# A change to a kernel

A Trainium2 kernel in Tile. Each change is traced through the code before it is run; then its result is given, and at the end why.

## The inputs

From the reference program:

~~~python
kernel_name = 'mk_seq_preln_d2_jaxref_r8_d6b3ec'
~~~

The reference program's inputs, by name, type and shape:

~~~text
L0_attn_x: float32 [2, 1024, 128]
L0_attn_Wq: float32 [16, 64, 128]
L0_attn_bq: float32 [16, 64]
L0_attn_Wk: float32 [16, 64, 128]
L0_attn_bk: float32 [16, 64]
L0_attn_Wv: float32 [16, 64, 128]
L0_attn_bv: float32 [16, 64]
L0_attn_proj: float32 [1024, 128]
L0_ffn_W: float32 [128, 128]
L0_ffn_Wp: float32 [32, 128]
L0_ffn_bp: float32 [32]
L0_ffn_sim: float32 [32, 4]
L0_ffn_temp: float32 [1]
L0_ffn_Wd0: float32 [1, 128]
L0_ffn_Wu0: float32 [128, 1]
L0_ffn_Wd1: float32 [2, 128]
L0_ffn_Wu1: float32 [128, 2]
L0_ffn_Wd2: float32 [4, 128]
L0_ffn_Wu2: float32 [128, 4]
L0_ffn_Wd3: float32 [8, 128]
L0_ffn_Wu3: float32 [128, 8]
L1_attn_W_k: float32 [128, 128]
L1_attn_W_v: float32 [128, 128]
L1_attn_W_o: float32 [128, 128]
L1_ffn_Wr1: float32 [128, 32]
L1_ffn_br1: float32 [32]
L1_ffn_Wr2: float32 [32, 8]
L1_ffn_br2: float32 [8]
L1_ffn_Ws1: float32 [128, 512]
L1_ffn_bs1: float32 [512]
L1_ffn_Ws2: float32 [512, 128]
L1_ffn_bs2: float32 [128]
L1_ffn_We1: float32 [8, 128, 512]
L1_ffn_be1: float32 [8, 512]
L1_ffn_We2: float32 [8, 512, 128]
L1_ffn_be2: float32 [8, 128]
~~~

## The kernel

This version passes the check below. Parts that the changes do not touch are left out, as marked.

~~~python
import math
from contextlib import ExitStack, contextmanager
import concourse.bass as bass
import concourse.tile as tile
from concourse import mybir
from concourse.masks import make_identity
from concourse._compat import with_exitstack
FP = mybir.dt.float32
AF = mybir.ActivationFunctionType
ALU = mybir.AluOpType
AX = mybir.AxisListType
P = 128
EPS = 1e-5
NEG = -1e30
@with_exitstack
def two_layers(ctx: ExitStack, tc: tile.TileContext, a: dict, out: bass.AP):
    nc = tc.nc
    V, S, G, T = nc.vector, nc.scalar, nc.gpsimd, nc.tensor
    B, SEQ, D = a["L0_attn_x"].shape
    H, DH, _ = a["L0_attn_Wq"].shape
    NC = H * DH // P
    NB = SEQ // P
    NT = B * NB
    TOK = B * SEQ
    NG = TOK // 512
    ranks = [a[f"L0_ffn_Wd{i}"].shape[0] for i in range(4)]
    roff = [sum(ranks[:i]) for i in range(4)]
    NR = sum(ranks)
    NP = a["L0_ffn_Wp"].shape[0]
    H1, DK = 16, 8
    NE, _, I = a["L1_ffn_We1"].shape
    NF = I // P
    NH = a["L1_ffn_Wr1"].shape[1]
    const = ctx.enter_context(tc.tile_pool(name="const", bufs=1))
    xnp = ctx.enter_context(tc.tile_pool(name="xnp", bufs=2))
    work = ctx.enter_context(tc.tile_pool(name="work", bufs=3))
    small = ctx.enter_context(tc.tile_pool(name="small", bufs=4))
    banks = {}
    @contextmanager
    def dealt(waits="pool", **tags):
        assert sum(n * size for n, size in tags.values()) == 8
        with tc.tile_pool(name="ps", bufs=1, space=bass.MemoryType.PSUM, reuse_waits=waits) as pool:
            banks.update(pool=pool, tags=tags)
            yield
    def bank(tag):
        n, size = banks["tags"][tag]
        return banks["pool"].tile([P, size, 512], FP, tag=tag, name=f"{tag}p", bufs=n)
    def big():
        return bank("big")
    def tr():
        return bank("tr").rearrange("p o (j q) -> p (o j) q", q=P)
    def acc():
        return bank("acc").rearrange("p o (j q) -> p (o j) q", q=P)
    def mm(o, lhsT, rhs, start=True, stop=True):
        T.matmul(o, lhsT=lhsT, rhs=rhs, start=start, stop=stop)
    def bcast(ap, axis, shape):
        return ap.unsqueeze(axis).to_broadcast(list(shape))
    x = const.tile([P, NT, D], FP, name="x")
# ... lines 59 to 62 left out
    ident = const.tile([P, P], FP, name="ident")
    make_identity(nc, ident)
    NS = (2 * SEQ + NE * (P - 1)) // P
    dram = ctx.enter_context(tc.tile_pool(name="dram", bufs=1, space=bass.MemoryType.DRAM))
    rows = [dram.tile([SEQ, D], FP, name=f"rows{b}") for b in range(B)]
    given = [dram.tile([NS * P, D], FP, name=f"given{b}") for b in range(B)]
    def rsqrt_parts(y, v, least, op):
        c = small.tile(list(v.shape), FP, tag="rsq", name="rsq")
        def bound():
            V.tensor_scalar(c, v, least, None, op)
        def guess():
            S.activation(y, c, AF.Ln)
            S.activation(y, y, AF.Exp, scale=-0.5)
        def refine():
            V.tensor_tensor(c, c, y, ALU.mult)
            V.tensor_tensor(c, c, y, ALU.mult)
            V.tensor_scalar(c, c, -0.5, 1.5, ALU.mult, ALU.add)
            V.tensor_tensor(y, y, c, ALU.mult)
        return bound, guess, refine
    def rsqrt(*of):
        for part in rsqrt_parts(*of):
            part()
    def layernorm_T():
        xnT = xnp.tile([P, TOK], FP, tag="xnT", name="xnT")
        for g in range(NG):
            mv = small.tile([P, 4, 2], FP, tag="mv", name="mv")
            for j in range(4):
                st = small.tile([P, V.BN_STATS_DIM], FP, tag="st", name="st")
                V.bn_stats(st, x[:, 4 * g + j, :])
                V.bn_aggr(mv[:, j, :], st)
            rstd = small.tile([P, 4], FP, tag="rstd", name="rstd")
            rsqrt(rstd, mv[:, :, 1], EPS, ALU.add)
            t = tr()
            for j in range(4):
                xn = work.tile([P, D], FP, tag="xn", name="xn")
# ... lines 98 to 104 left out
    def transposed(dst, src):
        n, m = src.shape
        t = tr()
        T.transpose(t[:m, 0, :n], src, ident[:n, :n])
        V.tensor_copy(dst, t[:m, 0, :n])
    wkT = const.tile([P, D], FP, name="wkT")
    m2 = const.tile([P, D], FP, name="m2")
    iota = const.tile([P, 1, NE], FP, name="iota")
    for e in range(NE):
        G.memset(iota[:, :, e : e + 1], float(NE - e))
    wr1 = const.tile([P, NH], FP, name="wr1")
    br1 = const.tile([NH, 1], FP, name="br1")
    wr2 = const.tile([NH, NE], FP, name="wr2")
    br2 = const.tile([P, 1, NE], FP, name="br2")
    be1 = const.tile([P, (NE + 1) * NF], FP, name="be1")
    be2 = const.tile([NE + 1, D], FP, name="be2")
    NQ = H1 // 4
    side_of = const.tile([P, 4], FP, name="side_of")
    pre = ExitStack()
    pp0 = pre.enter_context(tc.tile_pool(name="pre", bufs=1, side="right"))
    own = [pp0.tile([P, NB, H1, 32], FP, name="own0")]
    lT, rT = [[pp0.tile([P, SEQ], FP, name=f"{k}T0{g}") for g in range(2)] for k in "lr"]
    lT, rT = [lT], [rT]
    flat = lambda side, part: side.rearrange("p n h k -> p (n h) k")[:, :, part]
    def fill(side, eng):
        eng.memset(flat(side, slice(DK + 2, 32)), 0.0)
        eng.memset(flat(side, slice(DK + 2, DK + 3)), 1.0)
    def prepare(b, c, one, on, scratch):
        n = b * NB + 4 * c
        L = own[b][:, 4 * c : 4 * c + 4]
        w = {}
        def rows():
            qp = one()
            for j in range(4):
                mm(qp[:, j, :], xn2T[:, bass.ts(n + j, P)], wkT)
            q3 = qp.rearrange("p j (h k) -> p (j h) k", k=DK)
            (S.copy if on is S else V.tensor_copy)(flat(L, slice(0, DK)), q3)
            w["sq"] = scratch()
            G.tensor_tensor(w["sq"], flat(L, slice(0, DK)), flat(L, slice(0, DK)), ALU.mult)
        def squares():
            nsq = small.tile([P, 4 * H1], FP, tag="nsq", name="nsq", bufs=1)
            V.tensor_reduce(nsq, w["sq"], AX.X, ALU.add, negate=True)
            V.tensor_copy(flat(L, slice(DK, DK + 2)), bcast(nsq, 2, [P, 4 * H1, 2]))
        def turn(g, one=one, on=on):
            t = one()
            for j in range(4):
                T.transpose(t[:, j, :], L[:, j, 4 * g : 4 * g + 4, :].rearrange("p h k -> p (h k)"), ident)
            t = t.rearrange("p j q -> p (j q)")
            for k, dst in enumerate((lT[b][g], rT[b][g])):
                dst = dst[:, c * 512 : (c + 1) * 512]
                by, plus = side_of[:, 2 * k : 2 * k + 1], side_of[:, 2 * k + 1 : 2 * k + 2]
                if on is S:
                    S.activation(dst, t, AF.Identity, bias=plus, scale=by)
                else:
                    V.tensor_scalar(dst, t, by, plus, ALU.mult, ALU.add)
        return rows, squares, lambda *of: lambda: turn(*of)
    mid = ctx.enter_context(ExitStack())
    side = mid.enter_context(tc.tile_pool(name="side", bufs=1))
    W = NR + 4 + NP
    wall = side.tile([P, D + W], FP, name="wall")
    brow = side.tile([P, 1, W], FP, name="brow")
    wu = side.tile([P, 2, D], FP, name="wu")
    G.memset(wu, 0.0)
    downs = [side.tile([P, P], FP, name=f"down{i}") for i in range(2)]
# ... lines 169 to 171 left out
    with ExitStack() as l0:
        wp = l0.enter_context(tc.tile_pool(name="l0w", bufs=1))
        wqkvT = wp.tile([P, 3, H * DH], FP, name="wqkvT")
        RH = SEQ // H
        M2 = H // 2
        assert 2 * DH == P and 2 * RH == P and NC == NB and NB == 8
        proj = wp.tile([P, M2, D], FP, name="proj")
        bz = wp.tile([P, H], FP, name="bz")
        bqk = wp.tile([P, 2 * NC], FP, name="bqk")
        mask = wp.tile([P, SEQ], FP, name="mask")
# ... lines 182 to 188 left out
        qkv = l0.enter_context(tc.tile_pool(name="qkv", bufs=3))
        zp = l0.enter_context(tc.tile_pool(name="zp", bufs=3))
        early = l0.enter_context(ExitStack())
        early.enter_context(dealt(big=(2, 2), tr=(2, 1), acc=(2, 1)))
        stage = early.enter_context(tc.tile_pool(name="stage", bufs=1))
        nat = []
        for i, k in enumerate("qkv"):
            w = stage.tile([P, NC, D], FP, name=f"nat_{k}")
# ... lines 197 to 201 left out
        bnat = stage.tile([2 * NC, P], FP, name="bnat")
        for i, k in enumerate("qk"):
            nc.gpsimd.dma_start(
                bnat[i * NC : (i + 1) * NC, :],
                a[f"L0_attn_b{k}"].rearrange("(c two) d -> c (two d)", two=2),
            )
        vnat = stage.tile([H, 2, DH], FP, name="vnat")
# ... lines 209 to 216 left out
        for k, src in names.items():
            raw[k] = stage.tile(list(src.shape), FP, name=f"raw_{k}")
            nc.gpsimd.dma_start(raw[k], src)
        raw["wd"] = stage.tile([NR, D], FP, name="raw_wd")
        raw["wu"] = stage.tile([P, P], FP, name="raw_wu")
# ... lines 222 to 229 left out
        simI = stage.tile([NP, 4 + NP], FP, name="simI")
        nc.gpsimd.dma_start(simI[:, :4], a["L0_ffn_sim"])
        bp = stage.tile([NP, 1], FP, name="bp")
        nc.gpsimd.dma_start(bp, a["L0_ffn_bp"].unsqueeze(1))
        temp = stage.tile([P, 1], FP, name="temp")
# ... lines 235 to 239 left out
        raw["be1"] = stage.tile([(NE + 1) * NF, P], FP, name="raw_be1")
# ... lines 241 to 245 left out
        xn2T = xnp.tile([P, TOK], FP, tag="xnT", name="xn2T")
        for i in range(3):
            for c0 in range(0, NC, 4):
                t = tr()
                for c in range(4):
# ... lines 251 to 253 left out
        def sides_of_rows():
            row = stage.tile([P, 4, 4, 32], FP, name="row")
            G.memset(row, 0.0)
            for k, part, value in (
                (0, slice(0, DK), 1.0), (0, slice(DK + 1, DK + 2), 1.0), (1, slice(DK, DK + 1), 1.0),
                (2, slice(0, DK), 2.0), (2, slice(DK, DK + 1), 1.0), (3, slice(DK + 1, DK + 2), 1.0),
            ):
                G.memset(row[:, k, :, part], value)
            row = row.rearrange("p k h j -> p k (h j)")
            G.tensor_tensor(row, row, bcast(ident, 1, [P, 4, P]), ALU.mult)
            V.tensor_reduce(side_of, row, AX.X, ALU.add)
        def small_weights():
# ... lines 266 to 276 left out
            sq = stage.tile([NP, 4], FP, name="simsq")
            V.tensor_tensor(sq, sim, sim, ALU.mult)
            ones = stage.tile([NP, P], FP, name="ones")
# ... lines 280 to 282 left out
            colscale = stage.tile([P, 4], FP, name="colscale")
            rsqrt(colscale, t[:, 0, :4], 1e-24, ALU.max)
            V.tensor_scalar(temp, temp, float(math.log(1.0 / 0.01)), None, ALU.min)
            S.activation(temp, temp, AF.Exp)
            V.tensor_scalar(colscale, colscale, temp, None, ALU.mult)
            t = tr()
            mm(t[:, 0, :4], raw["wp"], sim)
            V.tensor_tensor(wall[:, sc : sc + 4], t[:, 0, :4], colscale, ALU.mult)
            V.tensor_copy(simI[:, 4:], ident[:NP, :NP])
            V.tensor_scalar(ones, ones, bp, None, ALU.mult)
            t = tr()
            mm(t[:, 0, : 4 + NP], ones, simI)
# ... lines 295 to 297 left out
            wvT = stage.tile([P, D], FP, name="wvT")
            woT = stage.tile([P, D], FP, name="woT")
            transposed(wvT, raw["wv"])
            transposed(woT, raw["wo"])
            bd = stage.tile([P, D], FP, name="bd")
            t = tr()
            mm(t[:, 0, :], wvT, wkT)
            V.tensor_scalar(bd, t[:, 0, :], 1.0 / math.sqrt(DK), None, ALU.mult)
            bd3 = bd.rearrange("p (h k) -> p h k", k=DK)
            G.affine_select(
# ... lines 308 to 317 left out
        SC = 1.0 / math.sqrt(DH)
        def project(unit):
            b, c = divmod(unit["n"], NC)
            q = unit["q"] = qkv.tile([P, NB, 2, DH], FP, tag="q", name="q")
            k = unit["k"] = qkv.tile([P, SEQ], FP, tag="k", name="k")
            v = unit["v"] = qkv.tile([P, NB, P], FP, tag="v", name="v", bufs=4)
            cols = bass.ts(c, P)
            def heads(which, xs):
                t = acc().rearrange("p j q -> p (j q)")
                for hh in range(2):
                    hs = slice(hh * DH, (hh + 1) * DH)
                    mm(t[hs, :], wqkvT[:, which, c * P + hh * DH : c * P + (hh + 1) * DH], xs)
                return t
            def do_q(j, xs):
                t = heads(0, xs)
                S.activation(
                    q[:, 4 * j : 4 * j + 4].rearrange("p i r u -> p i u r"),
                    t.rearrange("p (i u r) -> p i u r", r=2, u=DH),
                    AF.Identity, bias=bqk[:, c : c + 1], scale=-SC,
                )
            def do_k(j, xs):
                t = heads(1, xs)
                V.tensor_scalar(k[:, bass.ts(j, 512)], t, bqk[:, NC + c : NC + c + 1], None, ALU.add)
            def do_v(j, xs):
                t = acc()
                for i in range(4):
                    for half in range(2):
                        hs = slice(half * DH, (half + 1) * DH)
                        mm(t[hs, i, :], xs[:, i * P + half * DH : i * P + (half + 1) * DH], wqkvT[:, 2, cols])
                S.copy(v[:, 4 * j : 4 * j + 4, :], t)
            out = []
            for f in (do_q, do_k, do_v):
                for j in range(SEQ // 512):
                    xs = xnT[:, b * SEQ + j * 512 : b * SEQ + (j + 1) * 512]
                    out.append(lambda f=f, j=j, xs=xs: f(j, xs))
            return out
        def scores(it):
            i, unit = it["i"], it["unit"]
            n = (i + 1) * P
            it["sc"] = [bank("sc").rearrange("p c q -> p (c q)")[:, :n] for hh in range(2)]
            for o in range(0, n, 512):
                w = min(512, n - o)
                for hh in range(2):
                    hs = slice(hh * DH, (hh + 1) * DH)
                    mm(
                        it["sc"][hh][:, o : o + w],
                        unit["q"][hs, i].rearrange("p r u -> p (r u)"), unit["k"][hs, o : o + w],
                    )
        def weigh(it):
            n = (it["i"] + 1) * P
            it["sum"] = small.tile([P, 2], FP, tag="sums", name="sums")
            it["p"] = []
            for hh in range(2):
                nmax = small.tile([P, 1], FP, tag="nmax", name="nmax")
                p = pp.tile([P, SEQ], FP, tag=f"p{hh}", name=f"p{hh}")
                V.tensor_tensor_reduce(
                    out=p[:, :n], in0=it["sc"][hh], in1=mask[:, SEQ - n :],
                    scale=1.0, scalar=-NEG, op0=ALU.add, op1=ALU.min, accum_out=nmax,
                )
                S.activation(
                    p[:, :n], p[:, :n], AF.Exp, bias=nmax, scale=-1.0,
                    accum_out=it["sum"][:, hh : hh + 1],
                )
                it["p"].append(p)
        def divide(it):
            n = (it["i"] + 1) * P
            r = small.tile([P, 2], FP, tag="rz", name="rz")
            V.reciprocal(r, it["sum"])
            for hh in range(2):
                p = it["p"][hh]
                G.tensor_scalar(p[:, :n], p[:, :n], r[:, hh : hh + 1], SC, ALU.mult, ALU.mult)
        def flip(it, *heads):
            i, g = it["i"], it["i"] // 2
            group = it["group"]
            for hh in heads:
                if i % 2 == 0:
                    group["pT", hh] = tp.tile(
                        [P, 2 * g + 2, 2, 2, DH], FP, tag=f"pT{g}{hh}", name=f"pT{g}{hh}"
                    )
            t = bank("flip").rearrange("p r (j u) -> p r j u", u=DH)
            for k, hh in enumerate(heads):
                it["t", hh] = t[:, :, 4 * k : 4 * k + i + 1, :]
                for j in range(i + 1):
                    for r in range(2):
                        rs = slice(r * DH, (r + 1) * DH)
                        T.transpose(it["t", hh][:, r, j, :], it["p"][hh][rs, bass.ts(j, P)], ident[rs, rs])
        def keep(it, hh):
            i = it["i"]
            copy = (V.tensor_copy, S.copy)[hh]
            copy(
                it["group"]["pT", hh][:, : i + 1, i % 2].rearrange("p j r u -> p r j u"), it["t", hh]
            )
        def attend(group):
            g, unit = group["g"], group["unit"]
            v = unit["v"]
            z = zs[:, 256 * (g // 2) : 256 * (g // 2) + 256]
            def head(hh):
                for j in range(2 * g + 2):
                    i0 = max(0, j - 2 * g)
                    for r in range(2):
                        mm(
                            z[r * DH : (r + 1) * DH, hh * P + i0 * DH : (hh + 1) * P],
                            v[:, j, hh * DH : (hh + 1) * DH],
                            group["pT", hh][:, j, i0:, r, :],
                            start=j == 0, stop=j == 2 * g + 1,
                        )
            def leave():
                zT, c = unit["zT"], unit["n"] % NC
                V.tensor_tensor(
                    zT[:, :, :, 16 * g : 16 * g + 16].rearrange("p m h q -> p h q m"),
                    z.rearrange("p (h q m) -> p h q m", h=2, m=M2),
                    bz[:, 2 * c : 2 * c + 2].unsqueeze(2).unsqueeze(3).to_broadcast([P, 2, 16, M2]), ALU.add,
                )
                if g == 3:
                    ends.append(unit)
            if g < 2:
                return [lambda: (head(0), head(1), leave())]
            return [lambda: head(0), lambda: (head(1), leave())]
        def finish(unit):
            o2 = acc()
            n, zT = unit["n"], unit["zT"]
            for m in range(M2):
                for hh in range(2):
                    mm(
                        o2[hh * DH : (hh + 1) * DH, 0, :], zT[:, m, hh, :], proj[:, m, :],
                        start=m == 0, stop=m == M2 - 1,
                    )
            V.tensor_tensor(x[:, n, :], o2[:, 0, :], x[:, n, :], ALU.add)
        def measure(pair, j):
            st = small.tile([P, V.BN_STATS_DIM], FP, tag="st", name="st")
            V.bn_stats(st, x[:, pair["n0"] + j, :])
            V.bn_aggr(pair["mv"][:, j, :], st)
        def normed(pair, both):
            n0 = pair["n0"]
            def first():
                pair["mv"] = small.tile([P, 2, 2], FP, tag="mv2", name="mv2")
                measure(pair, 0)
            def start():
                measure(pair, 1)
                pair["rstd"] = small.tile([P, 2], FP, tag="rstd2", name="rstd2")
                pair["parts"] = rsqrt_parts(pair["rstd"], pair["mv"][:, :, 1], EPS, ALU.add)
                pair["parts"][0]()
            def guess():
                pair["parts"][1]()
            def end():
                pair["parts"][2]()
                xn = pair["xn"] = side.tile([P, 2, D], FP, tag="xn2", name="xn2", bufs=2)
                for j in range(2):
                    G.tensor_scalar(
                        xn[:, j, :], x[:, n0 + j, :], pair["mv"][:, j, 0:1], pair["rstd"][:, j : j + 1],
                        ALU.subtract, ALU.mult,
                    )
            return ([first] if both else []) + [start, guess, end]
        def turned(xs, dst):
            t = spare[0]()
            for j in range(xs.shape[1]):
                for half in range(2):
                    hs = slice(half * DH, (half + 1) * DH)
                    mm(t[hs, j, :], xs[:, j, hs], ident)
            spare[1](dst, t[:, : xs.shape[1], :].rearrange("p j q -> p (j q)"))
        def tokens(lhsT, rhs, n, tag):
            t = spare[0]().rearrange("p j q -> p (j q)").rearrange("p (t q) -> p t q", t=2)
            for j in range(2):
                for half in range(2):
                    hs = slice(half * DH, (half + 1) * DH)
                    mm(t[hs, j, :n], lhsT(j)[:, hs], rhs(j))
            o = side.tile([P, 2, n], FP, tag=tag, name=tag)
            spare[1](o, t[:, :, :n])
            return o
        s2 = [P, 2, 4]
        def feed_forward(n0):
            pair = {"n0": n0}
            pair["mv"] = small.tile([P, 2, 2], FP, tag="mv2", name="mv2")
            x2 = x[:, n0 : n0 + 2, :]
            def turn():
                xT = pair["xT"] = side.tile([P, 2 * P], FP, tag="xT", name="xT")
                turned(pair["xn"], xT)
            def project():
                pair["o"] = tokens(lambda j: pair["xT"][:, bass.ts(j, P)], lambda j: wall, D + W, "o")
            def split():
                o = pair["o"]
                G.tensor_tensor(x2, x2, o[:, :, :D], ALU.add)
                r = pair["r"] = side.tile([P, 2, W], FP, tag="r", name="r")
                G.tensor_tensor(r, o[:, :, D:], brow.to_broadcast([P, 2, W]), ALU.add)
                p2 = pair["p2"] = side.tile([P, 2, NP], FP, tag="p2", name="p2")
                G.tensor_tensor(p2, r[:, :, NR + 4 :], r[:, :, NR + 4 :], ALU.mult)
            def rank():
                red = pair["red"] = small.tile([P, 2], FP, tag="red2", name="red2")
                V.tensor_reduce(red, pair["p2"], AX.X, ALU.add)
                pair["norm"] = small.tile([P, 2], FP, tag="norm2", name="norm2")
                pair["parts"] = rsqrt_parts(pair["norm"], red, 1e-24, ALU.max)
                pair["parts"][0]()
            def guess_norm():
                pair["parts"][1]()
            def scale():
                pair["parts"][2]()
                lg = pair["lg"] = small.tile(s2, FP, tag="lg2", name="lg2")
                V.tensor_tensor(lg, pair["r"][:, :, NR : NR + 4], bcast(pair["norm"], 2, s2), ALU.mult)
            def order():
                lg = pair["lg"]
                top = small.tile([P, 2], FP, tag="top2", name="top2")
                hot = pair["hot"] = small.tile(s2, FP, tag="hot2", name="hot2")
                V.tensor_reduce(top, lg, AX.X, ALU.max)
                V.tensor_tensor(hot, lg, bcast(top, 2, s2), ALU.is_equal)
                V.tensor_tensor(lg, lg, bcast(top, 2, s2), ALU.subtract)
            def soften():
                S.activation(pair["lg"], pair["lg"], AF.Exp)
            def choose():
                red, hot, lg, r = pair["red"], pair["hot"], pair["lg"], pair["r"]
                V.tensor_tensor(hot, hot, iota[:, :, :4].to_broadcast(s2), ALU.mult)
                V.tensor_reduce(red, hot, AX.X, ALU.max)
                V.tensor_tensor(hot, hot, bcast(red, 2, s2), ALU.is_equal)
                V.tensor_tensor(hot, hot, lg, ALU.mult)
                V.tensor_reduce(red, lg, AX.X, ALU.add)
                V.reciprocal(red, red)
                V.tensor_tensor(hot, hot, bcast(red, 2, s2), ALU.mult)
            def weight():
                hot, r = pair["hot"], pair["r"]
                d = pair["d"] = downs[(n0 // 2) % 2]
                for e in range(4):
                    part = slice(roff[e], roff[e] + ranks[e])
                    V.tensor_tensor(
                        d.rearrange("p (t k) -> p t k", t=2)[:, :, part], r[:, :, part],
                        hot[:, :, e : e + 1].to_broadcast([P, 2, ranks[e]]), ALU.mult,
                    )
            def turn_down():
                dT = pair["dT"] = side.tile([P, P], FP, tag="dT", name="dT")
                turned(pair["d"].unsqueeze(1), dT)
            def up():
                pair["u"] = tokens(lambda j: pair["dT"], lambda j: wu[:, j, :], D, "u")
            def add():
                G.tensor_tensor(x2, x2, pair["u"], ALU.add)
            def turn_again():
                turned(pair["xn"], xn2T[:, n0 * P : (n0 + 2) * P])
            start, guess, end = normed(pair, False)
            first2, start2, guess2, end2 = normed(pair, True)
            plan = [
                (4, start), (5, guess), (6, end), (14, turn), (17, project), (17, split), (18, rank),
                (19, guess_norm), (20, scale), (22, order), (23, soften), (24, choose), (24, weight),
                (25, turn_down), (29, up), (29, add), (30, first2), (32, start2), (33, guess2), (34, end2),
                (37, turn_again),
            ]
            if n0 >= NT - 6:
                plan = [
                    (4, start), (5, guess), (6, end), (7, turn), (8, project), (8, split), (10, rank),
                    (11, guess_norm), (12, scale), (12, order), (13, soften), (14, choose), (14, weight),
                    (15, turn_down), (16, up), (16, add), (18, first2), (18, start2), (19, guess2), (20, end2),
                    (21, turn_again),
                ]
            if n0 >= NT - 4:
                plan = [(at - 2, f) for at, f in plan]
            firsts = (guess, turn, project, guess_norm, soften, turn_down, up, guess2, turn_again)
            return pair, [(at, f in firsts, f) for at, f in plan]
        def scratch():
            q = qkv.tile([P, NB, 2, DH], FP, tag="q", name="sq").rearrange("p i r u -> p (i r u)")
            return q[:, : 4 * H1 * DK].rearrange("p (n k) -> p n k", k=DK)
        def ahead():
            (rows0, squares0, turn0), (rows1, squares1, turn1) = [
                prepare(0, c, acc, S, scratch) for c in range(2)
            ]
            turns.extend([turn0, turn1])
            return [rows0, lambda: (squares0(), rows1()), lambda: (squares1(), turn0(0)())] + [
                turn1(0), turn0(1), turn1(1)
            ]
        units = [{"n": n} for n in range(B * NC)]
        for unit in units:
            groups = [{"g": g, "unit": unit} for g in range(NB // 2)]
            unit["items"] = [{"unit": unit, "group": groups[i // 2], "i": i} for i in range(NB)]
        items = []
        for n in range(-1, len(units)):
            for i in range(4):
                if n >= 0:
                    items.append(units[n]["items"][4 + i])
                if n + 1 < len(units):
                    items.append(units[n + 1]["items"][i])
        transposed(bz, vnat.rearrange("h r d -> h (r d)"))
        V.tensor_scalar(bz, bz, SC, None, ALU.mult)
        V.tensor_scalar(bqk[:, :NC], bqk[:, :NC], -SC, None, ALU.mult)
        small_weights()
        sides_of_rows()
        early.close()
        pp = l0.enter_context(tc.tile_pool(name="pp", bufs=3))
        tp = l0.enter_context(tc.tile_pool(name="tp", bufs=1))
        l0.enter_context(dealt(sc=(2, 2), flip=(1, 2), z=(1, 1), acc=(1, 1)))
        for piece in project(units[0]):
            piece()
        zs = bank("z")[:, 0, :]
        longs, shorts, later, ends = [], [], [], []
        LAG = 2
        order = {
            mybir.EngineType.PE, mybir.EngineType.DVE, mybir.EngineType.Activation, mybir.EngineType.Pool
        }
        l0.enter_context(tc.manual_schedule(engines=order))
        fill(own[0], G)
        n = 0
        events = {}
        turns = []
        pair = None
        while n < len(items) + LAG or longs or shorts or ends or later:
            it = items[n] if n < len(items) else None
            old = items[n - LAG] if LAG <= n < len(items) + LAG else None
            now = events.pop(n, [])
            if it and it["i"] == 0:
                u = it["unit"]["n"]
                it["unit"]["zT"] = zp.tile([P, M2, 2, RH], FP, tag="zT", name="zT")
                later += project(units[u + 1]) if u + 1 < len(units) else ahead()
            both = old and old["i"] < 4
            if old:
                flip(old, *range(1 + both))
                keep(old, 0)
            if 1 <= n <= len(items):
                divide(items[n - 1])
            if it:
                scores(it)
            if old:
                if not both:
                    flip(old, 1)
                keep(old, 1)
            for first, f in now:
                if first:
                    f()
            if it:
                weigh(it)
            for first, f in now:
                if not first:
                    f()
            if shorts and (not it or it["i"] >= 4):
                shorts.pop(0)()
            if longs and (not it or it["i"] < 4 or it["unit"] is units[-1]):
                longs.pop(0)()
            if ends and (not it or it["i"] == 2 or it["unit"] is units[-1]):
                unit = ends.pop(0)
                finish(unit)
                if unit["n"] % 2 == 0:
                    pair, plan = feed_forward(unit["n"])
                    events.setdefault(n + 6, []).append((False, lambda pair=pair: measure(pair, 0)))
                else:
                    for at, first, f in plan:
                        events.setdefault(n + at, []).append((first, f))
            elif later and not (it and it["i"] == 5):
                later.pop(0)()
            if old and old["i"] % 2:
                (longs if old["i"] >= 4 else shorts).extend(attend(old["group"]))
            n += 1
    sides = [e for at in sorted(events) for e in sorted(events[at], key=lambda e: not e[0])]
    def first_max(hot, top, l, red, shape):
        V.tensor_reduce(top, l, AX.X, ALU.max)
        V.tensor_tensor(hot, l, bcast(top, 2, shape), ALU.is_equal)
        V.tensor_tensor(hot, hot, iota[:, :, : shape[2]].to_broadcast(shape), ALU.mult)
        V.tensor_reduce(red, hot, AX.X, ALU.max)
        V.tensor_tensor(hot, hot, bcast(red, 2, shape), ALU.is_equal)
    s8 = [P, NB, NE]
    xnT1 = []
    shared = {}
    def route(b, one, rp, cst):
        n0 = b * NB
        r = {}
        shared.setdefault("rp", rp)
        new = lambda k, shape, dt=FP: r.setdefault(k, rp.tile(shape, dt, name=f"{k}_{b}"))
        tokens = lambda c: slice((n0 + 4 * c) * P, (n0 + 4 * c + 4) * P)
        def stats(c):
            mv = r["mv"] if c else new("mv", [P, NB, 2])
            for j in range(4 * c, 4 * c + 4):
                st = small.tile([P, V.BN_STATS_DIM], FP, tag="st", name="st")
                V.bn_stats(st, x[:, n0 + j, :])
                V.bn_aggr(mv[:, j, :], st)
        def bound():
            new("rstd", [P, NB])
            r["parts"] = rsqrt_parts(r["rstd"], r["mv"][:, :, 1], EPS, ALU.add)
            r["parts"][0]()
        def guess():
            r["parts"][1]()
        def refine():
            r["parts"][2]()
            new("xn", [P, NB, D])
        def normal(c):
            for j in range(4 * c, 4 * c + 4):
                G.tensor_scalar(
                    r["xn"][:, j, :], x[:, n0 + j, :], r["mv"][:, j, 0:1], r["rstd"][:, j : j + 1],
                    ALU.subtract, ALU.mult,
                )
            nc.sync.dma_start(
                rows[b][4 * c * P : 4 * (c + 1) * P, :].rearrange("(j p) e -> p j e", p=P),
                r["xn"][:, 4 * c : 4 * c + 4, :],
            )
        def turn(c):
            if not xnT1:
                xnT1.append(xnp.tile([P, TOK], FP, tag="xnT", name="xnT1"))
            t = one()
            for j in range(4):
                T.transpose(t[:, j, :], r["xn"][:, 4 * c + j, :], ident)
            V.tensor_copy(xnT1[0][:, tokens(c)], t.rearrange("p j q -> p (j q)"))
        def hidden(c):
            t = one().rearrange("p j q -> p (j q)")
            mm(t[:NH, :], wr1, xnT1[0][:, tokens(c)])
            hT = r["hT"] = rp.tile([NH, 512], FP, tag="rh", name="rh", bufs=1)
            V.tensor_scalar(hT, t[:NH, :], br1, 0.0, ALU.add, ALU.max)
        def logits(c):
            t = one()
            lg = r["lg"] if c else new("lg", s8)
            for j in range(4):
                mm(t[:, j, :NE], r["hT"][:, bass.ts(j, P)], wr2)
            V.tensor_tensor(
                lg[:, 4 * c : 4 * c + 4, :], t[:, :, :NE], br2.to_broadcast([P, 4, NE]), ALU.add
            )
        def gates():
            lg, red = r["lg"], new("red", [P, NB])
            V.tensor_reduce(red, lg, AX.X, ALU.max)
            V.tensor_tensor(lg, lg, bcast(red, 2, s8), ALU.subtract)
        def soften():
            S.activation(r["lg"], r["lg"], AF.Exp)
        def divide():
            lg, red = r["lg"], r["red"]
            V.tensor_reduce(red, lg, AX.X, ALU.add)
            V.reciprocal(red, red)
            V.tensor_tensor(lg, lg, bcast(red, 2, s8), ALU.mult)
        def best():
            lg = r["lg"]
            first_max(new("hot0", s8), new("top0", [P, NB]), lg, r["red"], s8)
            V.scalar_tensor_tensor(
                lg.rearrange("p n e -> p (n e)"), r["hot0"].rearrange("p n e -> p (n e)"), -4.0,
                lg.rearrange("p n e -> p (n e)"), ALU.mult, ALU.add,
            )
        def second():
            first_max(new("hot1", s8), new("top1", [P, NB]), r["lg"], r["red"], s8)
            m = new("m", [P, NB + 1, NE])
            V.memset(m[:, NB:, :], 0.0)
            V.tensor_tensor(m[:, :NB, :], r["hot0"], r["hot1"], ALU.add)
        def rank():
            m = r["m"].rearrange("p n e -> p (n e)")
            t = one().rearrange("p j q -> p (j q)")[:, : (NB + 1) * NE]
            mm(t, cst["before"], m, stop=False)
            for s in range(1, NB + 1):
                mm(t[:, s * NE :], cst["ones"], m[:, : (NB + 1 - s) * NE], start=False, stop=s == NB)
            V.tensor_copy(new("rk", [P, NB + 1, NE]).rearrange("p n e -> p (n e)"), t)
        def place():
# ... lines 754 to 762 left out
            V.tensor_reduce(first, cmp, AX.X, ALU.add)
            V.tensor_scalar(nt, first, float(P), None, ALU.mult)
            V.tensor_tensor(rk[:, :NB, :], rk[:, :NB, :], bcast(nt, 1, s8), ALU.add)
        def slots():
            at = new("at", [P, 2, NB])
            for k in range(2):
                V.tensor_tensor(r["cmp"], r[f"hot{k}"], r["rk"][:, :NB, :], ALU.mult)
                V.tensor_reduce(at[:, k, :], r["cmp"], AX.X, ALU.add)
            V.tensor_copy(new("idx", [P, 2, NB], mybir.dt.int32), at)
        NC2 = 2 * NB
        def tiles():
            at = r["at"].rearrange("p k n -> p (k n)")
            ge = new("ge", [P, NC2, NS + 1])
            V.tensor_tensor(
                ge, bcast(at, 2, [P, NC2, NS + 1]), cst["edge"].to_broadcast([P, NC2, NS + 1]), ALU.is_ge
            )
            place = new("place", [P, NC2])
            V.tensor_reduce(place, ge, AX.X, ALU.add)
            V.tensor_scalar(place, place, -float(P), None, ALU.mult)
            V.tensor_tensor(place, place, at, ALU.add)
        def numbers():
            ge = r["ge"]
            V.tensor_tensor(ge[:, :, :NS], ge[:, :, :NS], ge[:, :, 1:], ALU.subtract)
            less = new("less", [P, NC2])
            V.tensor_tensor(less, cst["token"].rearrange("p k n -> p (k n)"), r["place"], ALU.subtract)
            V.tensor_tensor(ge[:, :, :NS], ge[:, :, :NS], bcast(less, 2, [P, NC2, NS]), ALU.mult)
            new("hot", [P, NC2, P])
        def mark(i0):
            for i in range(i0, i0 + 4):
                V.tensor_scalar(
                    r["hot"][:, i, :], cst["lane"], r["place"][:, i : i + 1], None, ALU.is_equal
                )
        def table():
            t = one().rearrange("p j q -> p (j q)")[:, :NS]
            for i in range(NC2):
                mm(t, r["hot"][:, i, :], r["ge"][:, i, :NS], start=i == 0, stop=i == NC2 - 1)
            V.tensor_scalar(
                new("from", [P, NS], mybir.dt.int32), t, cst["token"][:, 0, 0:1], float(P), ALU.add, ALU.add
            )
        def fetch(q):
            xs = r.setdefault("xs", {})[q] = shared["rp"].tile([P, 4, D], FP, tag="xs", name="xs", bufs=3)
            for j in range(min(4, NS - 4 * q)):
                G.indirect_dma_start(
                    out=xs[:, j, :], out_offset=None, in_=rows[b][:, :],
                    in_offset=bass.IndirectOffsetOnAxis(ap=r["from"][:, 4 * q + j : 4 * q + j + 1], axis=0),
                )
        r["fetch"] = fetch
        def owners():
            g = new("own", [1, NS, NE - 1])
            V.tensor_tensor(
                g, bcast(cst["edge"][:1, 0, :NS], 2, [1, NS, NE - 1]),
                bcast(r["nt"][:1, 1:], 1, [1, NS, NE - 1]), ALU.is_ge,
            )
            e = new("owner", [1, NS])
            V.tensor_reduce(e, g, AX.X, ALU.add)
            V.tensor_scalar(new("row", [1, NS], mybir.dt.int32), e, float(EW), None, ALU.mult)
        def differ():
            V.tensor_tensor(r["top1"], r["top1"], r["top0"], ALU.subtract)
        def soften_two():
            S.activation(r["top1"], r["top1"], AF.Exp, scale=0.5)
        def weights():
            a0, a1 = r["top0"], r["top1"]
            V.tensor_scalar(a0, a1, 1.0, None, ALU.add)
            V.reciprocal(a0, a0)
            V.tensor_tensor(a1, a1, a0, ALU.mult)
            w9 = new("w9", [P, NB, NE + 1])
            V.memset(w9[:, :, NE : NE + 1], 1.0)
            for k in range(2):
                V.tensor_tensor(r[f"hot{k}"], r[f"hot{k}"], bcast(r[f"top{k}"], 2, s8), ALU.mult)
            V.tensor_tensor(w9[:, :, :NE], r["hot0"], r["hot1"], ALU.add)
        def turn_weights(c):
            t = one()
            for j in range(4):
                T.transpose(t[: NE + 1, j, :], r["w9"][:, 4 * c + j, :], ident)
            V.tensor_copy(new(f"wt{c}", [NE + 1, 4, P]), t[: NE + 1])
        cut = lambda g, *of: [lambda c=c: g(c) for c in of]
        f = cut(stats, 0, 1) + [bound, guess, refine] + cut(normal, 0, 1)
        for c in range(2):
            f += [lambda c=c, g=g: g(c) for g in (turn, hidden, logits)]
        f += [gates, soften, divide, best, second, rank, place, slots, tiles, numbers]
        f += cut(mark, 0, 4, 8, 12) + [table, owners]
        f += [differ, soften_two, weights] + cut(turn_weights, 0, 1)
        return r, f
    spare[:] = tr, V.tensor_copy
    def aside():
        for _ in range(min(3, len(sides))):
            first, f = sides.pop(0)
            f()
            if first:
                return
    late = ctx.enter_context(tc.tile_pool(name="late", bufs=1))
    EW = I + NF * D + NF
    wx = late.tile([P, NE, EW], FP, name="wx")
    ws1 = late.tile([P, I], FP, name="ws1")
    ws2 = late.tile([P, NF, D], FP, name="ws2")
    cst = {
        k: late.tile(shape, FP, name=k) for k, shape in (
# ... lines 860 to 881 left out
    with ExitStack() as l1:
        lp = l1.enter_context(tc.tile_pool(name="l1", bufs=1))
        ep = l1.enter_context(tc.tile_pool(name="ep", bufs=3))
        own.append(lp.tile([P, NB, H1, 32], FP, name="own1"))
        fill(own[1], G)
        first = ExitStack()
        fq = first.enter_context(tc.tile_pool(name="first", bufs=1, side="right"))
        for k, sT in (("l", lT), ("r", rT)):
            sT[0] += [fq.tile([P, SEQ], FP, name=f"{k}T0{g}") for g in range(2, NQ)]
            sT.append([lp.tile([P, SEQ], FP, name=f"{k}T1{g}") for g in range(NQ)])
# ... lines 892 to 900 left out
        def weigh(it):
            b, g, half, tt = it["at"]
            e = ep.tile([P, 4, 512], FP, tag="e", name="e", bufs=2)
            sc = [big(), big()]
            for h in range(4):
                r = slice(h * 32, (h + 1) * 32)
                mm(sc[h // 2][:, h % 2, :], lT[b][g][r, bass.ts(tt, P)], rT[b][g][r, bass.ts(half, 512)])
            for pr in range(2):
                S.activation(e[:, 2 * pr : 2 * pr + 2, :], sc[pr], AF.Exp, scale=1.0 / math.sqrt(DK))
            it["e"] = e
        state = {}
        def gather(it):
# ... lines 913 to 921 left out
            if tt == NB - 1:
                cs = ep.tile([P, 4, P], FP, tag="cs", name="cs", bufs=2)
                V.tensor_copy(cs, state["c"])
                return cs
            return None
        ctxs = {}
        def settle(it, cs):
# ... lines 929 to 933 left out
            r = small.tile([P, 16, 1], FP, tag="rc", name="rc")
            V.reciprocal(r, t4[:, :, DK + 2 : DK + 3])
            if g == 0:
                ctxs[b, half] = ep.tile([P, 4, NQ, 4 * DK], FP, tag="ctx", name="ctx", bufs=2)
# ... lines 938 to 947 left out
            def turn():
                t = tr()
                for j in range(4):
                    T.transpose(t[:, j, :], cx[:, j].rearrange("p g k -> p (g k)"), ident)
                w["cT"] = ep.tile([P, 4, P], FP, tag="cT", name="cT", bufs=1)
                V.tensor_copy(w["cT"], t)
            def leave():
                o4 = tr()
                for j in range(4):
                    mm(o4[:, j, :], w["cT"][:, j, :], m2)
                n = b * NB + 4 * half
                V.tensor_tensor(x[:, n : n + 4, :], o4, x[:, n : n + 4, :], ALU.add)
            return [turn, leave]
        soon = [turns[c](g, tr, V) for g in range(2, NQ) for c in range(2)]
        rest = [constants]
        for c in range(2):
            rows1, squares1, turn1 = prepare(
                1, c, tr, V, lambda: ep.tile([P, 4 * H1, DK], FP, tag="cs", name="sq", bufs=2)
            )
            rest += [rows1, squares1] + [turn1(g) for g in range(NQ)]
        items = [
            {"at": (b, g, half, tt)}
            for b in range(B)
# ... lines 971 to 975 left out
        def biases():
            V.tensor_copy(
                wx[:, :, I + NF * D :], be1[:, : NE * NF].rearrange("p (e f) -> p e f", e=NE)
            )
        done = None
        pieces = []
        l1.enter_context(tc.manual_schedule(engines=order))
        after = []
        for n in range(len(items) + 4):
            if n == len(items) // 2 + 1:
                first.close()
                pre.close()
                r0 = ctx.enter_context(tc.tile_pool(name="r0", bufs=1, side="right"))
                routed[0], pieces = route(0, tr, r0, cst)
                pieces += [biases, lambda: routed[0]["fetch"](0), lambda: routed[0]["fetch"](1)]
            if n < len(items):
                weigh(items[n])
            if done is not None:
                after = settle(*done)
                done = None
            elif after:
                after.pop(0)()
            elif soon and (n % 2 or not sides):
                soon.pop(0)()
            elif sides:
                aside()
            elif rest:
                rest.pop(0)()
            elif n > len(items) // 2 + 3 and pieces:
                pieces.pop(0)()
            if 1 <= n <= len(items):
                cs = gather(items[n - 1])
                if cs is not None:
                    done = (items[n - 1], cs)
    with ExitStack() as f1:
        f1.enter_context(dealt(up=(4, 1), tr=(2, 1), acc=(2, 1)))
        fp = f1.enter_context(tc.tile_pool(name="f1", bufs=1))
        oview = out.rearrange("b (n p) e -> p (b n) e", p=P)
        hidden = f1.enter_context(tc.tile_pool(name="hidden", bufs=2))
# ... lines 1015 to 1020 left out
        def stage(job):
            if "g" not in job:
                row = nc.values_load(
                    routed[job["b"]]["row"][0:1, job["t"] : job["t"] + 1], engines=[mybir.EngineType.DVE],
                    min_val=0, max_val=(NE - 1) * EW, skip_runtime_bounds_check_because="it is a count of comparisons with NE - 1 experts",
                )
                w = job["w"] = fp.tile([P, EW], FP, tag="w", name="w", bufs=4)
                V.tensor_copy(w, wxf[:, bass.ds(row, EW)])
        def turn(job):
            if "g" not in job and job["t"] % 4 == 0:
                xs = routed[job["b"]]["xs"][job["t"] // 4]
                n = min(4, NS - job["t"])
                t = tr()
                for j in range(n):
                    T.transpose(t[:, j, :], xs[:, j, :], ident)
                xsT = returned["xsT"] = fp.tile([P, 4, P], FP, tag="xsT", name="xsT", bufs=2)
                V.tensor_copy(xsT[:, :n, :], t[:, :n, :])
            if "g" not in job:
                job["x"] = returned["xsT"][:, job["t"] % 4, :]
        def up(job):
            if "g" in job:
                h = job["h"] = hidden.tile([P, NF, 512], FP, tag="h", name="h")
                for f in range(NF):
                    t = bank("up").rearrange("p o q -> p (o q)")
                    mm(t, ws1[:, bass.ts(f, P)], xnT[:, bass.ts(job["g"], 512)])
                    S.activation(h[:, f, :], t, AF.Silu, bias=be1[:, NE * NF + f : NE * NF + f + 1])
            else:
                w = job["w"]
                h = job["h"] = hidden.tile([P, NF, P], FP, tag="hs", name="hs", bufs=3)
                t = bank("up").rearrange("p o (f q) -> p (o f) q", f=NF)
                for f in range(NF):
                    mm(t[:, f, :], w[:, bass.ts(f, P)], job["x"])
# ... lines 1053 to 1056 left out
        def down(job):
            h = job["h"]
            if "g" in job:
# ... lines 1060 to 1068 left out
                o = fp.tile([P, 4, D], FP, tag="out", name="out", bufs=2)
# ... lines 1070 to 1079 left out
            if t % 4 == 3 or t == NS - 1:
                q, n = t - t % 4, t % 4 + 1
                y = fp.tile([P, 4, D], FP, tag="y", name="y", bufs=3)
# ... lines 1083 to 1086 left out
        def fetch(b, j):
            y = returned[b, j] = fp.tile([P, 2, D], FP, tag="back", name="back", bufs=4)
            for k in range(2):
                G.indirect_dma_start(
                    out=y[:, k, :], out_offset=None, in_=given[b][:, :],
                    in_offset=bass.IndirectOffsetOnAxis(ap=routed[b]["idx"][:, k, j : j + 1], axis=0),
                )
        def combine(b, j):
            for k in range(2):
                V.scalar_tensor_tensor(
                    x[:, b * NB + j, :], returned[b, j][:, k, :], routed[b][f"top{k}"][:, j : j + 1],
                    x[:, b * NB + j, :], ALU.mult, ALU.add,
                )
        f1.enter_context(tc.manual_schedule(engines=order))
        after = {}
        at = lambda n, f, *of: after.setdefault(n, []).append(lambda: f(*of))
        NQS = -(-NS // 4)
        for i in range(2, 2 * NQS):
            b, q = divmod(i, NQS)
            n = 4 * (i - 3) if i < NQS else NS - 2 * (NQS + 3 - i) if i < NQS + 3 else NS + 4 * (i - NQS - 3)
            at(max(n, 0), lambda b, q: routed[b]["fetch"](q), b, q)
        for j in range(NB):
# ... lines 1109 to 1118 left out
        stage(jobs[0])
        turn(jobs[0])
        stage(jobs[1])
        for n in range(len(jobs) + 1):
            if n + 1 < len(jobs):
                turn(jobs[n + 1])
            if n < len(jobs):
                up(jobs[n])
            if n + 2 < len(jobs):
                stage(jobs[n + 2])
            if n:
                down(jobs[n - 1])
            for f in after.get(n, []):
                f()
            for _ in range(min(2, len(pieces))):
                pieces.pop(0)()
_INS = [
# ... lines 1136 to 1142 left out
def kernel(**inputs):
# ... lines 1144 to 1150 left out
    for name in _INS:
        v = _np.ascontiguousarray(inputs[name])
        arrays[f"in_{name}_dram"] = v
        args[name] = nc.dram_tensor(
# ... lines 1155 to 1157 left out
    out = nc.dram_tensor("out_0_dram", shape, _mybir.dt.from_np(_np.dtype("float32")), kind="ExternalOutput").ap()
# ... lines 1159 to 1163 left out
~~~

## The check

Each version is built for the chip and then run in the instruction-level simulator with its race detector on. The run must end, and the outputs must be finite and agree with the reference within bounds. A version can fail by a data race, a semaphore race, a deadlock, NaN or inf, wrong values, a read of memory that it has not written, or a refusal by the build. The simulator fills memory that was never written with NaN and refuses most reads of bytes that still belong to an earlier tile. Tile gives a tile its slot at its first write; tiles of one tag take their slots in the order in which the code first writes them, while other ready work may be reordered; a deadlock over slots is found when the kernel is built.

## Change 1, to the kernel above

~~~diff
--- before.py
+++ after.py
@@ -428,7 +428,8 @@
                     z.rearrange("p (h q m) -> p h q m", h=2, m=M2),
                     bz[:, 2 * c : 2 * c + 2].unsqueeze(2).unsqueeze(3).to_broadcast([P, 2, 16, M2]), ALU.add,
                 )
-                if g == 3:
+                unit["left"] -= 1
+                if not unit["left"]:
                     ends.append(unit)
             if g < 2:
                 return [lambda: (head(0), head(1), leave())]
@@ -564,7 +565,6 @@
                     (15, turn_down), (16, up), (16, add), (18, first2), (18, start2), (19, guess2), (20, end2),
                     (21, turn_again),
                 ]
-            if n0 >= NT - 4:
                 plan = [(at - 2, f) for at, f in plan]
             firsts = (guess, turn, project, guess_norm, soften, turn_down, up, guess2, turn_again)
             return pair, [(at, f in firsts, f) for at, f in plan]
@@ -579,7 +579,7 @@
             return [rows0, lambda: (squares0(), rows1()), lambda: (squares1(), turn0(0)())] + [
                 turn1(0), turn0(1), turn1(1)
             ]
-        units = [{"n": n} for n in range(B * NC)]
+        units = [{"n": n, "left": NB // 2} for n in range(B * NC)]
         for unit in units:
             groups = [{"g": g, "unit": unit} for g in range(NB // 2)]
             unit["items"] = [{"unit": unit, "group": groups[i // 2], "i": i} for i in range(NB)]
@@ -588,8 +588,10 @@
             for i in range(4):
                 if n >= 0:
                     items.append(units[n]["items"][4 + i])
-                if n + 1 < len(units):
+                if n + 2 < len(units):
                     items.append(units[n + 1]["items"][i])
+        items += [units[-1]["items"][i] for i in (2, 3, 0, 1)]
+        tail = items.index(units[-2]["items"][4])
         transposed(bz, vnat.rearrange("h r d -> h (r d)"))
         V.tensor_scalar(bz, bz, SC, None, ALU.mult)
         V.tensor_scalar(bqk[:, :NC], bqk[:, :NC], -SC, None, ALU.mult)
@@ -617,10 +619,12 @@
             it = items[n] if n < len(items) else None
             old = items[n - LAG] if LAG <= n < len(items) + LAG else None
             now = events.pop(n, [])
-            if it and it["i"] == 0:
+            if it and "zT" not in it["unit"]:
                 u = it["unit"]["n"]
                 it["unit"]["zT"] = zp.tile([P, M2, 2, RH], FP, tag="zT", name="zT")
-                later += project(units[u + 1]) if u + 1 < len(units) else ahead()
+                later += project(units[u + 1]) if u + 1 < len(units) else []
+            if n == tail:
+                later += ahead()
             both = old and old["i"] < 4
             if old:
                 flip(old, *range(1 + both))
@@ -641,11 +645,11 @@
             for first, f in now:
                 if not first:
                     f()
-            if shorts and (not it or it["i"] >= 4):
+            if shorts and (it is None or it["i"] >= 4 or n >= tail):
                 shorts.pop(0)()
-            if longs and (not it or it["i"] < 4 or it["unit"] is units[-1]):
+            if longs and (it is None or it["i"] < 4 or n >= tail):
                 longs.pop(0)()
-            if ends and (not it or it["i"] == 2 or it["unit"] is units[-1]):
+            if ends and (it is None or it["i"] == 2 or n >= tail):
                 unit = ends.pop(0)
                 finish(unit)
                 if unit["n"] % 2 == 0:
~~~

### Trace

**1. The diff, hunk by hunk.**
- `leave`: `ends.append(unit)` now waits for `unit["left"]` to reach 0. It touches no memory.
- `feed_forward`: the line `if n0 >= NT - 4:` goes. `plan = [(at - 2, f) ...]` keeps its deeper indent, so it falls inside `if n0 >= NT - 6:`. It touches the event times of one more pair, and through them the `side` pool's tags (`xT`, `o`, `r`, `p2`, `d`, `dT`, `u`, `xn2`).
- `units`: gains `"left": NB // 2`, which is 4.
- `items`: the last unit runs 4, 5, 6, 7, 2, 3, 0, 1, and `tail` is new.
- Main loop: `zT` and `project` hang on the unit's first item, and `ahead()` moves to `n == tail`.
- Pops of `shorts`, `longs` and `ends`: freed from `tail` on.

**2. Item numbers.** NB is 8 by the assert, and `own` and the route code use b = 0 and 1, so B = 2, with 16 units and NT = 16. Items 0..3 are u0's first four. Item 4+8n+2i is (u_n, 4+i) and the next is (u_{n+1}, i), for n up to 13. Items 116..119 are (u14, 4..7), 120..123 (u15, 4..7), and 124..127 (u15, 2, 3, 0, 1), so the length stays 128. Can `items.index(...)` recurse without end through the cyclic dicts? Dict comparison meets differing `"n"` first, or differing `"g"` within u14, and stops. `tail` = 116.

**3. Is u15 projected before its first scores at n = 120?** `later += project(units[15])` happens at u14's first item, n = 109. Pops come at 109, 111, 112, 114, 115 and 116 (110 has i = 5, and 113 goes to `ends`). That is six pieces for six, and `ahead()`, appended at 116, queues behind them. Closed.

**4. Tail slots.** The `pT` tags have one slot each. u15's g2 is first written by the `keep` of item 120 at n = 122, and u14's g2 is attended at 120 and 121. g3 is written at 124 and attended for u14 at 122 and 123. g1 is written at 126, with its attend at 118. The scratch `sq` tiles take the `q` slots of u13 (last scores at 114) and u14 (last scores at 119), at 119 and 120. The `zT` of u15 reuses u12's, finished at 113. All close.

**5. Pair 12 and pair 14.** u12 finishes at 113 and u13 at 118; `measure` runs at 119 and `start` at 120. u14 finishes at 123, and `measure` is due at 129. u15's g0 is extended at 129 and popped at 130, `left` becomes 0, `finish` runs at 130, and `start` falls at 132. Does `start` ever precede `measure(pair, 0)`? No: 119 < 120 and 129 < 132. Events from 131 on become `sides`, sorted by time.

**6. Do freed pops break the `z` bank?** A short group may run between `head(0)` and `head(1)` of a long one. Its `start` clears written-bits of the bank in those quadrants, but by the Trainium skill's PSUM page it clears bits and not data. `head(0)` has already ended with its `stop`, so nothing more accumulates there. The halves `256 * (g // 2)` are disjoint. Closed.

**7. Which pairs does the dedented guard move?** n0 = 12 and 14 were already shifted by 2. n0 = 10 (`NT - 6`) is newly shifted. u11 finishes at item (u13, 2), n = 105. Pair 10 now has `start` 107, `guess` 108, `end` 109, `turn` 110, `project` and `split` at 111 (105 + 8 − 2), `rank` 113, `weight` 117.

**8. Does pair 10 now collide with pair 8?** Pair 8 (n0 = 8) is below `NT - 6`, so it keeps the long plan. u9 finishes at item (u11, 2), n = 89. Pair 8: `turn` 103, `project` and `split` 106, `rank` 107, `scale` 109, `order` 111, `choose` and `weight` at 89 + 24 = 113.
- `xT`: pair 8's is last read at 106, pair 10's is written at 110. Fine.
- `o`: read at 106, rewritten at 111. Fine.
- `p2`: read at 107, rewritten at 111. Fine.
- `r`: `pair["r"] = side.tile([P, 2, W], FP, tag="r", name="r")` in a pool with `bufs=1`. Pair 8's `r` is still read in `weight`, `r[:, :, part]`, at n = 113. Pair 10's `split` first writes a new `r` at n = 111.

Before the change pair 10's `split` stood at 113. `events[113]` held pair 8's `choose` and `weight` first, because they were inserted at n = 89, and both they and `split` are not in `firsts`. So `weight` was issued before the new `r`. Now the new `r` comes two trips before it.

**9. Can the slot still be freed?** The only slot of `r` is released after all accessors of pair 8's tile, so the GpSimd `tensor_tensor(r, ...)` of n = 111 waits for the Vector multiplies of `weight` at n = 113. The manual schedule names PE, DVE, Activation and Pool in `order`, so these run in the written order.
- On Pool, behind that `split`, stands `divide(items[111])`, issued at n = 112.
- On PE, `flip(old, ...)` at n = 113 has old = item 111, and transposes the `p` that this divide writes.
- On Vector, `keep(old, 0)` of n = 113 copies that flip's bank, and it comes before the event functions of 113, `weight` among them.

So `split` waits for `weight`, `weight` stands behind `keep`, `keep` waits for `flip`, `flip` waits for `divide`, and `divide` stands behind `split`. The cycle closes, and no other slot exists for `r`.

**10. Could a missing line break the cycle?** The left-out lines hold constants and weight loads, none of which redefines `r` or the `side` pool, whose `bufs=1` is printed. With another B, the times of pairs NT−8 and NT−6 shift together, so the two-trip overlap stays.

**11. Other places.** `xn2` has two slots: writes at 109, 122, 123, 134, 136 and 148, each after the read of the tile it replaces. `downs` alternates, with pair 10 on index 1 and pair 12 on index 0. `turns` is filled once at 116 and read later in layer 1. None of these fails.

**12. Forecast.** The new tail order traces clean. The fault is the moved guard: pair 10's `r` is demanded while pair 8 still needs its own, and the fixed queue orders make the wait circular on every schedule. The building of the kernel should report a deadlock over slots before any value is computed.

Verdict before the run: it deadlocks (chance of passing: 4 in 100).

### Result

The version deadlocked.

~~~text
DeadlockException: Deadlock detected!
Tile r_7358 (needed by I-7359, InstTensorTensor from kernel.py::502) is waiting for a slot of tag 'r' (without tag= or offset=, a tile's tag is its name) of pool 'side' (bufs=1); all of that tag's slots are held by r_7010.
If the tiles on a line above must be live at the same time, raise bufs= for their tag or give some of them another tag.
  line 1163, in kernel: with _tile.TileContext(nc) as tc:
~~~

## Trying a fix

Steps 7 to 9 found this. `r_7358`, wanted by `I-7359`, is pair 10's `r` from `split`; `r_7010`, holding the only slot, is pair 8's, still needed by `weight`. The repair must put `split` back behind `weight`; restoring `if n0 >= NT - 4:` does so without more memory.

~~~diff
--- before.py
+++ after.py
@@ -566,4 +566,5 @@
                     (21, turn_again),
                 ]
+            if n0 >= NT - 4:
                 plan = [(at - 2, f) for at, f in plan]
             firsts = (guess, turn, project, guess_norm, soften, turn_down, up, guess2, turn_again)
~~~

Pair 10's `split` returns to trip 113, where pair 8's `weight` is issued first. Pair 12 writes its `r` at 124, after pair 10's `weight` at 119. The `xn2` writes at 111, 122, 123 and 125 each find a slot already read out. The new tail order keeps its earlier `finish` trips. The remaining risk is a second wait or race in that tail, hidden by the first, but the slot counts recounted there close. Chance of passing: 88 in 100.

The patched version passed the check.

The pass confirms that restoring the guard removes the deadlock; it was simulated, not run on a chip. The patch cures the fault for the check. It gives up pair 10's two-trip advance, one part of the change. "The repair must put `split` back behind `weight`" is too strong: a second slot for `r`, where memory allows, or an earlier `weight` for pair 8 would also serve. No other printed place needs mending.

## Why change 1 failed

The deciding rule is in the code: `r` has one slot, and `tc.manual_schedule(engines=order)` fixes each queue's order. A new tile written ahead of the old one's last reader waits for that reader, and nothing behind it on the queue can pass.

Before the change `weight` and `split` shared trip 113, and the order of insertion put `weight` first. In that order the old tile's last reader stood ahead of the new tile's first write.

On a chip. The build stops while the instructions are being ordered, so no program exists and nothing reaches a chip.

The trace in hindsight. Steps 8 and 9 decided it. Step 11 is false in a count: "writes at 109, 122, 123, 134, 136 and 148" gives one write at 123, but in the failing version two fall there, pair 8's `end2` at 89 + 34 and pair 10's at 105 + 20 - 2. The second replaces pair 12's tile of 122, whose `turn` at 123 is a first event, so the conclusion stands. Step 10 rests on left-out lines when it says what they hold; the message's `bufs=1` and tag settle that doubt. Step 8's list omits `dT`: both pairs touch it at 118, pair 8's `up` ahead of pair 10's `turn_down`. Step 1 lists `d` among the tags of `side`, but `pair["d"]` is one of the two fixed `downs` tiles; nothing rests on it. The failing run could not settle the clean tail; the patched version, which keeps the new tail order, bears it out.

To carry over. When one job's event times move in a manually ordered schedule, recount for each tag the last read of the tile whose slot is taken over against the new first write, and follow the queues between them for a cycle.
